# A change to a kernel

A Trainium2 kernel in Tile for eight cores. Each change is traced through the code before it is run; then its result is given, and at the end why.

## The inputs

From the reference program:

~~~python
kernel_name = 'mk_seq_preln_d1_jaxref_r4_e393f2'
~~~

The reference program's inputs, by name, type and shape, before any split over the cores:

~~~text
L0_attn_x: bfloat16 [32, 512, 256]
L0_attn_W_dq: bfloat16 [64, 256]
L0_attn_W_uq: bfloat16 [256, 64]
L0_attn_W_dkv: bfloat16 [64, 256]
L0_attn_W_uk: bfloat16 [256, 64]
L0_attn_W_uv: bfloat16 [256, 64]
L0_attn_W_o: bfloat16 [256, 256]
L0_ffn_weight: bfloat16 [256, 256]
L0_ffn_aux_weight1: bfloat16 [256, 256]
L0_ffn_aux_weight2: bfloat16 [256, 256]
L0_ffn_bias: bfloat16 [256]
~~~

## The kernel

This version passes the check below. Lines that stand in the diff are not repeated here, as marked.

~~~python
# ... lines 1 to 3 stand in the diff
AF = mybir.ActivationFunctionType
AX = mybir.AxisListType
F16, F32, BF16 = dt.float16, dt.float32, dt.bfloat16
NB, T, C, NH, HD, KVL = 4, 512, 256, 16, 16, 64
NEG = -60000.0
# ... lines 9 to 292 stand in the diff
~~~

## The check

Each version is built for the chip and then run in the instruction-level simulator with its race detector on. The run must end, and the outputs must be finite and agree with the reference within bounds. A version can fail by a data race, a semaphore race, a deadlock, NaN or inf, wrong values, a read of memory that it has not written, or a refusal by the build. The simulator fills memory that was never written with NaN and refuses most reads of bytes that still belong to an earlier tile. Tile gives a tile its slot at its first write; tiles of one tag take their slots in the order in which the code first writes them, while other ready work may be reordered; a deadlock over slots is found when the kernel is built. The race detector takes semaphore waits and drains, with what follows from them, as order. Queue order serves between TensorE's matmuls and transposes, except in the row-tile case below; on another engine it does not order a compute instruction's write after an earlier compute instruction's read, whatever the distance. It also counts as data races, when nothing orders them, two engines on one PSUM bank and 32-partition quadrant, reads included; two matmuls from different row tiles of one tiling mode into one bank and quadrant; and two Pool instructions in which different Q7 cores both read or both write the same 16 partitions, the cores being counted from each operand's start partition. A wait on an engine's compute instruction covers its earlier compute instructions. Most reads of SBUF or PSUM bytes last written under another tensor's name are refused, padding included.

## Change 1, to the kernel above

~~~diff
--- before.py
+++ after.py
@@ -1,3 +1,5 @@
+from collections import defaultdict
+from contextlib import ExitStack
 from concourse import mybir
 dt = mybir.dt
 ALU = mybir.AluOpType
@@ -9,284 +11,420 @@
 EPS = 1e-5
 def input_shard_spec():
     return {"L0_attn_x": (("core_a", "core_b", "hbm"), None, None)}
+LAG = 10
+NG = 6
+NQ = 4 * NB
 def kernel(tc, ins, outs):
+    with ExitStack() as es:
+        body(tc, ins, outs, es)
+def body(tc, ins, outs, es):
     nc = tc.nc
     out = outs[0]
     x = ins["L0_attn_x"]
-    with (
-        tc.sbuf_pool(name="cst", bufs=1) as cst,
-        tc.sbuf_pool(name="per", bufs=1) as per,
-        tc.sbuf_pool(name="wk", bufs=2) as wk,
-        tc.sbuf_pool(name="pt", bufs=3) as ptp,
-        tc.psum_pool(name="pmisc", bufs=2) as pmisc,
-        tc.psum_pool(name="psc", bufs=2) as psc,
-        tc.psum_pool(name="pst", bufs=2) as pst,
-    ):
-        xs = per.tile([128, NB, 4, C], BF16, name="xs")
-        for b in range(NB):
-            nc.sync.dma_start(out=xs[:, b], in_=x[b].rearrange("(j p) c -> p j c", p=128))
-        def load2(name, ap):
-            n, m = ap.shape
-            t = cst.tile([128, n // 128, m], BF16, name=name)
-            nc.scalar.dma_start(out=t[:], in_=ap.rearrange("(k p) m -> p k m", p=128))
-            return t
-        wdq = cst.tile([64, C], BF16, name="wdq")
-        nc.scalar.dma_start(out=wdq[:], in_=ins["L0_attn_W_dq"][:, :])
-        wuq = load2("wuq", ins["L0_attn_W_uq"])
-        wuk = load2("wuk", ins["L0_attn_W_uk"])
-        wdkv = cst.tile([64, C], BF16, name="wdkv")
-        nc.scalar.dma_start(out=wdkv[:], in_=ins["L0_attn_W_dkv"][:, :])
-        wuv = load2("wuv", ins["L0_attn_W_uv"])
-        wo = load2("wo", ins["L0_attn_W_o"])
-        w1 = load2("w1", ins["L0_ffn_weight"])
-        w2 = load2("w2", ins["L0_ffn_aux_weight1"])
-        w3 = load2("w3", ins["L0_ffn_aux_weight2"])
-        biast = cst.tile([128, C], BF16, name="biast")
-        nc.vector.memset(biast[:], 0.0)
-        nc.scalar.dma_start(out=biast[0:1, :], in_=ins["L0_ffn_bias"].rearrange("(o c) -> o c", o=1))
-        onesf = cst.tile([128, 512], F16, name="onesf")
-        nc.gpsimd.memset(onesf[:], 1.0)
-        ident = cst.tile([128, 128], F16, name="ident")
-        nc.gpsimd.affine_select(out=ident[:], in_=onesf[:, 0:128], pattern=[[1, 128]], base=0,
-                                channel_multiplier=-1, compare_op=ALU.is_equal, fill=0.0)
-        identb = cst.tile([128, 128], BF16, name="identb")
-        nc.vector.tensor_copy(out=identb[:], in_=ident[:])
-        bsel = cst.tile([128, 128], BF16, name="bsel")
-        nc.vector.memset(bsel[:], 0.0)
-        nc.vector.memset(bsel[0:1, :], 1.0)
-        zer = cst.tile([128, 512], F16, name="zer")
-        nc.vector.memset(zer[:], 0.0)
-        sel = cst.tile([128, 4, 128], F16, name="sel")
-        mskc = cst.tile([128, 4, 128], F16, name="mskc")
+    ET = mybir.EngineType
+    cst = es.enter_context(tc.sbuf_pool(name="cst", bufs=1))
+    per = es.enter_context(tc.sbuf_pool(name="per", bufs=1))
+    wk = es.enter_context(tc.sbuf_pool(name="wk", bufs=2))
+    ptp = es.enter_context(tc.sbuf_pool(name="pt", bufs=8))
+    psc = es.enter_context(tc.psum_pool(name="psc", bufs=2))
+    pst = es.enter_context(tc.psum_pool(name="pst", bufs=4))
+    es.enter_context(tc.manual_schedule(engines={ET.PE, ET.Activation, ET.DVE, ET.Pool, ET.SP}))
+    def pm(shape, dtype, name):
+        return pst.tile(shape, dtype, name=name, tag="b")
+    xs = per.tile([128, NB, 4, C], BF16, name="xs")
+    def load_x(b):
+        nc.sync.dma_start(out=xs[:, b], in_=x[b].rearrange("(j p) c -> p j c", p=128))
+    def load2(name, key):
+        ap = ins[key]
+        n, m = ap.shape
+        t = cst.tile([128, n // 128, m], BF16, name=name)
+        nc.sync.dma_start(out=t[:], in_=ap.rearrange("(k p) m -> p k m", p=128))
+        return t
+    wuq = load2("wuq", "L0_attn_W_uq")
+    wdq = cst.tile([64, C], BF16, name="wdq")
+    nc.sync.dma_start(out=wdq[:], in_=ins["L0_attn_W_dq"][:, :])
+    load_x(0)
+    wuk = load2("wuk", "L0_attn_W_uk")
+    wdkv = cst.tile([64, C], BF16, name="wdkv")
+    nc.sync.dma_start(out=wdkv[:], in_=ins["L0_attn_W_dkv"][:, :])
+    warm = cst.tile([128, 1], F32, name="warm")
+    nc.vector.memset(warm[:], 0.0)
+    nc.scalar.activation(out=warm[:], in_=warm[:], func=AF.Exp)
+    onesb = cst.tile([128, 128], BF16, name="onesb")
+    nc.vector.memset(onesb[:], 1.0)
+    onesf = cst.tile([128, 512], F16, name="onesf")
+    nc.vector.memset(onesf[:], 1.0)
+    negf = cst.tile([32, 512], F16, name="negf")
+    nc.vector.memset(negf[:], NEG)
+    zer = cst.tile([128, 32], F16, name="zer")
+    nc.vector.memset(zer[:], 0.0)
+    mhalf = cst.tile([128, 4], F32, name="mhalf")
+    nc.vector.memset(mhalf[:], -0.5)
+    bsel = cst.tile([128, 128], BF16, name="bsel")
+    nc.vector.memset(bsel[:], 0.0)
+    nc.vector.memset(bsel[0:1, :], 1.0)
+    biast = cst.tile([128, C], BF16, name="biast")
+    nc.vector.memset(biast[:], 0.0)
+    def select(out, in_, pattern, base, cm, op, fill):
+        nc.gpsimd.affine_select(out=out, in_=in_, pattern=pattern, base=base, channel_multiplier=cm,
+                                compare_op=op, fill=fill)
+    identb = cst.tile([128, 128], BF16, name="identb")
+    select(identb[:], onesb[:], [[1, 128]], 0, -1, ALU.is_equal, 0.0)
+    ident = cst.tile([128, 128], F16, name="ident")
+    select(ident[:], onesf[:, 0:128], [[1, 128]], 0, -1, ALU.is_equal, 0.0)
+    cq = cst.tile([32, 512], F16, name="cq")
+    ck = cst.tile([32, 512], F16, name="ck")
+    qPs = [per.tile([128, 4, T], F16, name=f"qP{u}") for u in range(2)]
+    kPs = [per.tile([128, 4, T], F16, name=f"kP{u}") for u in range(2)]
+    def code_rows(u):
+        for dst, src in ((qPs[u], cq), (kPs[u], ck)):
+            for r in range(4):
+                nc.sync.dma_start(out=dst[32 * r + 16:32 * r + 32],
+                                  in_=src[16:32, None, :].broadcast_to([16, 4, T]))
+    select(cq[:], onesf[0:32], [[1, 512]], 512, -32, ALU.is_ge, 0.0)
+    select(cq[:], cq[:], [[-1, 512]], -481, 32, ALU.is_ge, 0.0)
+    select(ck[:], negf[:], [[1, 512]], 480, -32, ALU.is_ge, 0.0)
+    select(ck[:], ck[:], [[0, 512]], -31, 1, ALU.not_equal, 1.0)
+    code_rows(0)
+    sel = cst.tile([128, 4, 128], F16, name="sel")
+    tri = cst.tile([128, 32], F16, name="tri")
+    triT = cst.tile([128, 32], F16, name="triT")
+    def fine_codes():
         for r in range(4):
             rs = slice(32 * r, 32 * r + 32)
-            nc.gpsimd.affine_select(out=sel[rs], in_=onesf[rs].rearrange("p (i t) -> p i t", i=4),
-                                    pattern=[[-32, 4], [1, 128]], base=0, channel_multiplier=-1,
-                                    compare_op=ALU.is_equal, fill=0.0)
-            nc.gpsimd.affine_select(out=mskc[rs], in_=zer[rs].rearrange("p (i t) -> p i t", i=4),
-                                    pattern=[[32, 4], [-1, 128]], base=0, channel_multiplier=1,
-                                    compare_op=ALU.is_ge, fill=NEG)
-        mskt = cst.tile([128, 4, 128], F16, name="mskt")
+            select(sel[rs], onesf[rs].rearrange("p (i t) -> p i t", i=4), [[-32, 4], [1, 128]], 0, -1,
+                   ALU.is_equal, 0.0)
+            select(tri[rs], zer[rs], [[-1, 32]], 0, 1, ALU.is_ge, NEG)
+    def fine_codes_t():
         for r in range(4):
             rs = slice(32 * r, 32 * r + 32)
-            nc.gpsimd.affine_select(out=mskt[rs], in_=zer[rs].rearrange("p (i t) -> p i t", i=4),
-                                    pattern=[[-32, 4], [1, 128]], base=0, channel_multiplier=-1,
-                                    compare_op=ALU.is_ge, fill=NEG)
-        onesrow = cst.tile([128, 1], F32, name="onesrow")
-        nc.vector.memset(onesrow[:], 0.0)
-        onec = cst.tile([128, 1], F32, name="onec")
-        nc.vector.memset(onec[:], 1.0)
-        for r in range(4):
-            rs = slice(32 * r, 32 * r + 32)
-            nc.gpsimd.affine_select(out=onesrow[rs], in_=onec[rs], pattern=[[1, 1]], base=16,
-                                    channel_multiplier=-1, compare_op=ALU.is_equal, fill=0.0)
-        mhalf = cst.tile([128, 4], F32, name="mhalf")
-        nc.vector.memset(mhalf[:], -0.5)
-        def pm(shape, dtype, name):
-            return pmisc.tile(shape, dtype, name=name, tag="m")
-        def transp(src, kin, name):
-            n = src.shape[2] // 128
-            t = cst.tile([128, n, kin * 128], BF16, name=name)
-            for a in range(n):
-                p = pm([128, kin, 128], BF16, "tp")
-                for k in range(kin):
-                    nc.tensor.transpose(p[:, k], src[:, k, a * 128:(a + 1) * 128], identb[:])
-                nc.vector.tensor_copy(out=t[:, a], in_=p[:].rearrange("p k m -> p (k m)"))
-            return t
-        wuqT = cst.tile([64, C], BF16, name="wuqT")
-        p = pm([64, 2, 128], BF16, "tp")
-        for k in range(2):
-            nc.tensor.transpose(p[:, k], wuq[:, k], identb[:])
-        nc.vector.tensor_copy(out=wuqT[:], in_=p[:].rearrange("p k m -> p (k m)"))
-        WQ = cst.tile([128, 2, NH, 32], F16, name="WQ")
-        WK = cst.tile([128, 2, NH, 32], F16, name="WK")
-        WV = cst.tile([128, 2, C], F16, name="WV")
-        nc.vector.memset(WQ[:], 0.0)
-        nc.vector.memset(WK[:], 0.0)
+            select(triT[rs], zer[rs], [[1, 32]], 0, -1, ALU.is_ge, NEG)
+    wuqT = cst.tile([64, C], BF16, name="wuqT")
+    WQ = cst.tile([128, 2, C], F16, name="WQ")
+    WK = cst.tile([128, 2, C], F16, name="WK")
+    WV = cst.tile([128, 2, C], F16, name="WV")
+    WF = cst.tile([128, 2, C], F16, name="WF")
+    AqT = cst.tile([128, 2, C], F16, name="AqT")
+    keffT = cst.tile([64, C], F16, name="keffT")
+    veff = cst.tile([64, C], F16, name="veff")
+    def transp2(src, dst):
+        p = pm([128, 2, 2, 128], BF16, "tp")
+        for a in range(2):
+            for k in range(2):
+                nc.tensor.transpose(p[:, a, k], src[:, k, a * 128:(a + 1) * 128], identb[:])
+        nc.scalar.copy(out=dst[:], in_=p[:].rearrange("p a k m -> p a (k m)"))
+    def two_halves(dst, lhs, rhs):
         p = pm([128, 2, C], F32, "wp")
         for k in range(2):
-            nc.tensor.matmul(p[:, k], lhsT=wdq[:, k * 128:(k + 1) * 128], rhs=wuqT[:], start=True, stop=True)
-        nc.vector.tensor_scalar(out=WQ[:, :, :, 0:16], in0=p[:].rearrange("p k (h d) -> p k h d", h=NH),
-                                scalar1=0.25, scalar2=None, op0=ALU.mult)
-        AqT = cst.tile([128, 2, C], F16, name="AqT")
-        p = pm([128, 2, C], F32, "wp")
-        for k in range(2):
-            nc.tensor.matmul(p[:, k], lhsT=wuqT[:, k * 128:(k + 1) * 128], rhs=wdq[:], start=True, stop=True)
-        nc.vector.tensor_copy(out=AqT[:], in_=p[:])
+            nc.tensor.matmul(p[:, k], lhsT=lhs[:, k * 128:(k + 1) * 128], rhs=rhs[:], start=True, stop=True)
+        return p
+    def contract(lhs, rhs):
         p = pm([64, C], F32, "wp")
         for k in range(2):
-            nc.tensor.matmul(p[:], lhsT=wuk[:, k], rhs=AqT[:, k], start=(k == 0), stop=(k == 1))
-        keffT = cst.tile([64, C], F16, name="keffT")
-        nc.vector.tensor_copy(out=keffT[:], in_=p[:])
+            nc.tensor.matmul(p[:], lhsT=lhs[:, k], rhs=rhs[:, k], start=(k == 0), stop=(k == 1))
+        return p
+    def full(lhs, rhs):
         p = pm([128, 2, C], F32, "wp")
+        for m in range(2):
+            for k in range(2):
+                nc.tensor.matmul(p[:, m], lhsT=lhs[:, k, m * 128:(m + 1) * 128], rhs=rhs[:, k],
+                                 start=(k == 0), stop=(k == 1))
+        return p
+    def ln_stats(src, j, mv, nm):
+        st = wk.tile([128, 6], F32, name="st" + nm)
+        nc.vector.bn_stats(out=st[:], in_=src[:, j])
+        nc.vector.bn_aggr(out=mv[:, j], in_=st[:])
+    def ln_rstd(mv, nm, js=slice(0, 4)):
+        rs = wk.tile([128, 4], F32, name="rs" + nm)
+        nc.gpsimd.tensor_scalar(out=rs[:, js], in0=mv[:, js, 1], scalar1=EPS, scalar2=None, op0=ALU.add)
+        nc.gpsimd.tensor_tensor(out=rs[:, js], in0=rs[:, js], in1=mhalf[:, js], op=ALU.pow)
+        return rs
+    def ln_apply(eng, xn, src, j, mv, rs):
+        eng.tensor_scalar(out=xn[:, j], in0=src[:, j], scalar1=mv[:, j, 0:1],
+                          scalar2=rs[:, j:j + 1], op0=ALU.subtract, op1=ALU.mult)
+    def ln_transpose(xn, xnT, copy):
+        pT = pm([128, 2, T], F16, "xT")
+        for j in range(4):
+            for k in range(2):
+                nc.tensor.transpose(pT[:, k, j * 128:(j + 1) * 128], xn[:, j, k * 128:(k + 1) * 128], ident[:])
+        copy(out=xnT[:], in_=pT[:])
+    state = {}
+    def a_alloc(b):
+        state[b] = dict(
+            qP=qPs[b % 2], kP=kPs[b % 2],
+            mv=wk.tile([128, 4, 2], F32, name="mv1"),
+            xn=wk.tile([128, 4, C], F16, name="xn1"),
+            xnT=wk.tile([128, 2, T], F16, name="xnT1"),
+            u={"q": wk.tile([128, 2, T], F16, name="qU"), "k": wk.tile([128, 2, T], F16, name="kU")},
+            V=wk.tile([128, 4, NH, 17], F16, name="V", bufs=3),
+            x2=wk.tile([128, 4, C], F32, name="x2", bufs=3),
+        )
+        nc.gpsimd.memset(state[b]["V"][:, :, :, 16:17], 1.0)
+        return state[b]
+    def a_proj(b, which, a, copy):
+        s = state[b]
+        u = s["u"][which]
+        dst = s["qP"] if which == "q" else s["kP"]
+        W = WQ if which == "q" else WK
+        p = pm([128, T], F32, "pj")
         for k in range(2):
-            nc.tensor.matmul(p[:, k], lhsT=wdkv[:, k * 128:(k + 1) * 128], rhs=keffT[:], start=True, stop=True)
-        nc.vector.tensor_copy(out=WK[:, :, :, 0:16], in_=p[:].rearrange("p k (h d) -> p k h d", h=NH))
-        woT = transp(wo, 2, "woT")
-        p = pm([64, C], F32, "wp")
-        for k in range(2):
-            nc.tensor.matmul(p[:], lhsT=wuv[:, k], rhs=woT[:, k], start=(k == 0), stop=(k == 1))
-        veff = cst.tile([64, C], F16, name="veff")
-        nc.vector.tensor_copy(out=veff[:], in_=p[:])
-        p = pm([128, 2, C], F32, "wp")
-        for k in range(2):
-            nc.tensor.matmul(p[:, k], lhsT=wdkv[:, k * 128:(k + 1) * 128], rhs=veff[:], start=True, stop=True)
-        nc.vector.tensor_copy(out=WV[:], in_=p[:])
-        def fold_ffn():
-            w1T = transp(w1, 2, "w1T")
-            W12T = cst.tile([128, 2, C], F16, name="W12T")
-            p = pm([128, 2, C], F32, "wp")
-            for m in range(2):
-                for k in range(2):
-                    nc.tensor.matmul(p[:, m], lhsT=w2[:, k, m * 128:(m + 1) * 128], rhs=w1T[:, k],
-                                     start=(k == 0), stop=(k == 1))
-            nc.vector.tensor_copy(out=W12T[:], in_=p[:])
-            WF = cst.tile([128, 2, C], F16, name="WF")
-            p = pm([128, 2, C], F32, "wp")
-            for m in range(2):
-                for k in range(2):
-                    nc.tensor.matmul(p[:, m], lhsT=W12T[:, k, m * 128:(m + 1) * 128], rhs=w3[:, k],
-                                     start=(k == 0), stop=(k == 1))
-            nc.vector.tensor_copy(out=WF[:], in_=p[:])
-            return WF
-        def layernorm(src, name):
-            st = wk.tile([128, 4, 6], F32, name="st" + name)
-            mv = wk.tile([128, 4, 2], F32, name="mv" + name)
+            nc.tensor.matmul(p[:], lhsT=W[:, k, a * 128:(a + 1) * 128], rhs=s["xnT"][:, k],
+                             start=(k == 0), stop=(k == 1))
+        copy(out=u[:, a], in_=p[:])
+        for q in range(2):
+            for r in range(4):
+                nc.sync.dma_start(out=dst[32 * r:32 * r + 16, 2 * a + q, :],
+                                  in_=u[64 * q + 16 * r:64 * q + 16 * r + 16, a, :])
+    def a_v(b, s2):
+        s = state[b]
+        p = pm([128, 2, C], F32, "pj")
+        for i in range(2):
+            st = 2 * s2 + i
+            for k in range(2):
+                nc.tensor.matmul(p[:, i], lhsT=s["xnT"][:, k, st * 128:(st + 1) * 128], rhs=WV[:, k],
+                                 start=(k == 0), stop=(k == 1))
+        nc.scalar.copy(out=s["V"][:, 2 * s2:2 * s2 + 2, :, 0:16], in_=p[:].rearrange("p s (h d) -> p s h d", h=NH))
+    def score(p, b, r, g, j):
+        qP, kP = state[b]["qP"], state[b]["kP"]
+        rs = slice(32 * r, 32 * r + 32)
+        kr = slice(32 * r, 32 * r + 31)
+        yield lambda: nc.tensor.matmul(p[:], lhsT=qP[kr, g, j * 128:(j + 1) * 128], rhs=kP[kr, g, 0:(j + 1) * 128],
+                                       start=True, stop=False, tile_position=(32 * r, 0))
+        for i in range(4):
+            c0 = j * 128 + 32 * i
+            yield lambda i=i, c0=c0: nc.tensor.matmul(p[:, c0:c0 + 32], lhsT=sel[rs, i], rhs=tri[rs],
+                                                      start=False, stop=(i == 3), tile_position=(32 * r, 0))
+    def reduce_max(out, in_):
+        nc.vector.tensor_reduce(out=out, in_=in_, axis=AX.X, op=ALU.max, negate=True)
+    def b_unit(n, k, nM):
+        b, g = divmod(n, 4)
+        p = psc.tile([128, 2, T], F32, name="sc")
+        if k < 4:
+            j, r0 = 3 - k // 2, 2 * (k % 2)
+            w = 128 * (j + 1)
+            ls = [list(score(p[:, h, 0:w], b, r0 + h, g, j)) for h in range(2)]
+            return ls, lambda: reduce_max(nM[:, r0:r0 + 2, j], p[:, :, 0:w])
+        r0 = 2 * (k % 2)
+        ls = [list(score(p[:, h, 0:256], b, r0 + h, g, 1)) + list(score(p[:, h, 256:384], b, r0 + h, g, 0))
+              for h in range(2)]
+        def fin():
+            reduce_max(nM[:, r0:r0 + 2, 1], p[:, :, 0:256])
+            reduce_max(nM[:, r0:r0 + 2, 0], p[:, :, 256:384])
+        return ls, fin
+    def b_finish(n, nM):
+        b, g = divmod(n, 4)
+        pT = pm([16, 128], F16, "mT")
+        nc.tensor.transpose(pT[:], nM[:].rearrange("p r j -> p (r j)"), ident[:])
+        mT = wk.tile([16, 128], F16, name="mTs")
+        nc.scalar.copy(out=mT[:], in_=pT[:])
+        for r in range(4):
+            nc.sync.dma_start(out=state[b]["qP"][32 * r + 31:32 * r + 32, g, :].rearrange("p (j t) -> p j t", j=4),
+                              in_=mT[4 * r:4 * r + 4, :])
+    UNITS = (((0, 0),), ((1, 0), (3, 384)), ((2, 0),))
+    def score_t(p, b, unit, r, g):
+        qP, kP = state[b]["qP"], state[b]["kP"]
+        rs = slice(32 * r, 32 * r + 32)
+        for i, off in unit:
+            w = T - i * 128
+            yield lambda i=i, off=off, w=w: nc.tensor.matmul(
+                p[:, off:off + w], lhsT=kP[rs, g, i * 128:(i + 1) * 128], rhs=qP[rs, g, i * 128:T],
+                start=True, stop=False, tile_position=(32 * r, 0))
+            for c in range(4):
+                c0 = off + 32 * c
+                yield lambda c=c, c0=c0: nc.tensor.matmul(
+                    p[:, c0:c0 + 32], lhsT=sel[rs, c], rhs=triT[rs],
+                    start=False, stop=(c == 3), tile_position=(32 * r, 0))
+    def c_unit(n, ui, r, heads):
+        b, g = divmod(n, 4)
+        unit = UNITS[ui]
+        p = pm([128, T], F32, "st")
+        tot = unit[-1][1] + T - unit[-1][0] * 128
+        e = ptp.tile([128, tot], F16, name=f"e{ui}")
+        for i, off in unit:
+            heads[r][i] = (e, off)
+        return list(score_t(p, b, unit, r, g)), lambda: nc.scalar.activation(out=e[:], in_=p[:, 0:tot], func=AF.Exp)
+    def pv(n, heads, po, rr):
+        b, g = divmod(n, 4)
+        V = state[b]["V"]
+        for r in rr:
             for j in range(4):
-                nc.vector.bn_stats(out=st[:, j], in_=src[:, j])
-                nc.vector.bn_aggr(out=mv[:, j], in_=st[:, j])
-            rs = wk.tile([128, 4], F32, name="rs" + name)
-            nm = wk.tile([128, 4], F32, name="nm" + name)
-            nc.gpsimd.tensor_scalar(out=rs[:], in0=mv[:, :, 1], scalar1=EPS, scalar2=None, op0=ALU.add)
-            nc.gpsimd.tensor_tensor(out=rs[:], in0=rs[:], in1=mhalf[:], op=ALU.pow)
-            nc.gpsimd.tensor_scalar(out=nm[:], in0=mv[:, :, 0], scalar1=-1.0, scalar2=None, op0=ALU.mult)
-            xn = wk.tile([128, 4, C], F16, name="xn" + name)
-            for j in range(4):
-                nc.gpsimd.tensor_scalar(out=xn[:, j], in0=src[:, j], scalar1=nm[:, j:j + 1],
-                                        scalar2=rs[:, j:j + 1], op0=ALU.add, op1=ALU.mult)
-            xnT = wk.tile([128, 2, T], F16, name="xnT" + name)
-            pT = pm([128, 2, T], F16, "xT")
-            for j in range(4):
-                for k in range(2):
-                    nc.tensor.transpose(pT[:, k, j * 128:(j + 1) * 128], xn[:, j, k * 128:(k + 1) * 128], ident[:])
-            nc.vector.tensor_copy(out=xnT[:], in_=pT[:])
-            return xnT
-        def stage_a(b):
-            xnT = layernorm(xs[:, b], "1")
-            qT = wk.tile([128, 4, T], F16, name="qT")
-            kT = wk.tile([128, 4, T], F16, name="kT")
-            for g in range(4):
-                p = pm([128, T], F32, "pj")
-                for k in range(2):
-                    nc.tensor.matmul(p[:], lhsT=WQ[:, k, 4 * g:4 * g + 4, :].rearrange("p h d -> p (h d)"),
-                                     rhs=xnT[:, k], start=(k == 0), stop=(k == 1))
-                nc.scalar.copy(out=qT[:, g], in_=p[:])
-                p = pm([128, T], F32, "pj")
-                for k in range(2):
-                    nc.tensor.matmul(p[:], lhsT=WK[:, k, 4 * g:4 * g + 4, :].rearrange("p h d -> p (h d)"),
-                                     rhs=xnT[:, k], start=(k == 0), stop=(k == 1))
-                nc.vector.tensor_scalar(out=kT[:, g], in0=p[:], scalar1=onesrow[:, 0:1], scalar2=None, op0=ALU.add)
-            V = wk.tile([128, 4, NH, 17], F16, name="V")
-            nc.gpsimd.memset(V[:, :, :, 16:17], 1.0)
-            for s2 in range(2):
-                p = pm([128, 2, C], F32, "pj")
-                for s in range(2):
-                    st = 2 * s2 + s
-                    for k in range(2):
-                        nc.tensor.matmul(p[:, s], lhsT=xnT[:, k, st * 128:(st + 1) * 128], rhs=WV[:, k],
-                                         start=(k == 0), stop=(k == 1))
-                nc.scalar.copy(out=V[:, 2 * s2:2 * s2 + 2, :, 0:16],
-                               in_=p[:].rearrange("p s (h d) -> p s h d", h=NH))
-            return qT, kT, V
-        def stage_b(qT, kT, g):
-            nM = wk.tile([128, 4, 4], F16, name="nM")
-            for j in range(4):
-                for r in range(4):
-                    n = (j + 1) * 128
-                    rs16 = slice(32 * r, 32 * r + 16)
-                    rs32 = slice(32 * r, 32 * r + 32)
-                    p = psc.tile([128, T], F32, name="sc")
-                    nc.tensor.matmul(p[:, 0:n], lhsT=qT[rs16, g, j * 128:(j + 1) * 128], rhs=kT[rs16, g, 0:n],
-                                     start=True, stop=False, tile_position=(32 * r, 0))
-                    for i in range(4):
-                        nc.tensor.matmul(p[:, j * 128 + 32 * i:n], lhsT=sel[rs32, i], rhs=mskc[rs32, i, 32 * i:128],
-                                         start=False, stop=(i == 3), tile_position=(32 * r, 0))
-                    nc.vector.tensor_reduce(out=nM[:, r, j:j + 1], in_=p[:, 0:n], axis=AX.X, op=ALU.max, negate=True)
-            pT = pm([16, 128], F16, "mT")
-            nc.tensor.transpose(pT[:], nM[:].rearrange("p r j -> p (r j)"), ident[:])
-            mT = wk.tile([16, 128], F16, name="mTs")
-            nc.scalar.copy(out=mT[:], in_=pT[:])
-            for r in range(4):
-                nc.sync.dma_start(out=qT[32 * r + 16:32 * r + 17, g, :].rearrange("p (j t) -> p j t", j=4),
-                                  in_=mT[4 * r:4 * r + 4, :])
-        def stage_c(qT, kT, V, g, y):
-            pts = []
-            for r2 in range(2):
-                row = []
-                for i in range(4):
-                    n = T - i * 128
-                    p = pst.tile([128, 2, T], F32, name="st")
-                    for rr in range(2):
-                        r = 2 * r2 + rr
-                        rs17 = slice(32 * r, 32 * r + 17)
-                        nc.tensor.matmul(p[:, rr, 0:n], lhsT=kT[rs17, g, i * 128:(i + 1) * 128],
-                                         rhs=qT[rs17, g, i * 128:T], start=True, stop=False,
-                                         tile_position=(32 * r, 0))
-                    for c in range(4):
-                        for rr in range(2):
-                            r = 2 * r2 + rr
-                            rs32 = slice(32 * r, 32 * r + 32)
-                            nc.tensor.matmul(p[:, rr, 0:32 * c + 32], lhsT=sel[rs32, c], rhs=mskt[rs32, c, 0:32 * c + 32],
-                                             start=False, stop=(c == 3), tile_position=(32 * r, 0))
-                    e = ptp.tile([128, 2, n], F16, name=f"e{i}")
-                    nc.scalar.activation(out=e[:], in_=p[:, :, 0:n], func=AF.Exp)
-                    row.append(e)
-                pts.append(row)
-            po = pm([128, 4, 4, 17], F32, "po")
-            for r in range(4):
-                for j in range(4):
-                    for i in range(j + 1):
-                        nc.tensor.matmul(po[:, j, r, :], lhsT=pts[r // 2][i][:, r % 2, (j - i) * 128:(j - i + 1) * 128],
-                                         rhs=V[:, i, 4 * g + r, :], start=(i == 0), stop=(i == j))
-            rec = wk.tile([128, 4, 4, 1], F32, name="rec")
-            nc.vector.reciprocal(out=rec[:], in_=po[:, :, :, 16:17])
-            nc.vector.tensor_tensor(out=y[:, :, 64 * g:64 * g + 64].rearrange("p j (h d) -> p j h d", h=4),
-                                    in0=po[:, :, :, 0:16], in1=rec[:].broadcast_to([128, 4, 4, 16]), op=ALU.mult)
-        def stage_d(b, y, WF):
-            x2 = wk.tile([128, 4, C], F32, name="x2")
-            for j in range(4):
-                nc.gpsimd.tensor_tensor(out=x2[:, j], in0=y[:, j], in1=xs[:, b, j], op=ALU.add)
-            xnT = layernorm(x2, "2")
-            ob = per.tile([128, 4, C], BF16, name=f"ob{b}")
-            th = wk.tile([128, 4, C], F16, name="th")
-            for s2 in range(2):
-                p = pm([128, 2, C], F32, "pj")
-                for s in range(2):
-                    j = 2 * s2 + s
-                    for k in range(2):
-                        nc.tensor.matmul(p[:, s], lhsT=xnT[:, k, j * 128:(j + 1) * 128], rhs=WF[:, k],
-                                         start=(k == 0), stop=False)
-                    nc.tensor.matmul(p[:, s], lhsT=bsel[:], rhs=biast[:], start=False, stop=True)
-                nc.scalar.activation(out=th[:, 2 * s2:2 * s2 + 2], in_=p[:], func=AF.Tanh)
-                for s in range(2):
-                    j = 2 * s2 + s
-                    nc.gpsimd.tensor_tensor(out=ob[:, j], in0=th[:, j], in1=x2[:, j], op=ALU.add)
-            every = per.tile([128, 8, 4 * C], BF16, name=f"every{b}")
-            with tc.collective(replica_groups=[list(range(8))], shared_outs=[every[:]], sems=1) as cc:
-                (recv,) = cc.sems
-                cc.remote_dma_broadcast_einops(every[:], ob[:].rearrange("p j c -> p (j c)"), remote_sem=recv,
-                                               repeat="R p f -> S p R f")
-                cc.wait_inc(recv, 16, acquire=[every[:]])
-            for r in range(8):
-                nc.sync.dma_start(out=out[NB * r + b].rearrange("(j p) c -> p j c", p=128),
-                                  in_=every[:, r].rearrange("p (j c) -> p j c", j=4))
-        WF = None
-        for b in range(NB):
-            qT, kT, V = stage_a(b)
-            y = wk.tile([128, 4, C], F32, name="y")
-            if b == 0:
-                WF = fold_ffn()
-            for g in range(4):
-                stage_b(qT, kT, g)
-                stage_c(qT, kT, V, g, y)
-            stage_d(b, y, WF)
+                for i in range(j + 1):
+                    e, off = heads[r][i]
+                    c0 = off + (j - i) * 128
+                    nc.tensor.matmul(po[:, j, r, :], lhsT=e[:, c0:c0 + 128], rhs=V[:, i, 4 * g + r, :],
+                                     start=(i == 0), stop=(i == j))
+    def pv_out(n, po, eng):
+        b, g = divmod(n, 4)
+        gs = slice(64 * g, 64 * g + 64)
+        rec = wk.tile([128, 4, 4, 1], F32, name="rec")
+        nc.vector.reciprocal(out=rec[:], in_=po[:, :, :, 16:17])
+        y = wk.tile([128, 4, 64], F32, name="y")
+        nc.vector.tensor_tensor(out=y[:].rearrange("p j (h d) -> p j h d", h=4),
+                                in0=po[:, :, :, 0:16], in1=rec[:].broadcast_to([128, 4, 4, 16]), op=ALU.mult)
+        eng.tensor_tensor(out=state[b]["x2"][:, :, gs], in0=y[:], in1=xs[:, b, :, gs], op=ALU.add)
+    def d_alloc(b):
+        state[b].update(
+            mv2=wk.tile([128, 4, 2], F32, name="mv2"),
+            xn2=wk.tile([128, 4, C], F16, name="xn2"),
+            xnT2=wk.tile([128, 2, T], F16, name="xnT2"),
+            th=wk.tile([128, 4, C], F16, name="th"),
+            ob=per.tile([128, 4, C], BF16, name=f"ob{b}"),
+        )
+    def d_ffn(b, s2, eng):
+        s = state[b]
+        p = pm([128, 2, C], F32, "pj")
+        for i in range(2):
+            j = 2 * s2 + i
+            for k in range(2):
+                nc.tensor.matmul(p[:, i], lhsT=s["xnT2"][:, k, j * 128:(j + 1) * 128], rhs=WF[:, k],
+                                 start=(k == 0), stop=False)
+            nc.tensor.matmul(p[:, i], lhsT=bsel[:], rhs=biast[:], start=False, stop=True)
+        sl = slice(2 * s2, 2 * s2 + 2)
+        nc.scalar.activation(out=s["th"][:, sl], in_=p[:], func=AF.Tanh)
+        eng.tensor_tensor(out=s["ob"][:, sl], in0=s["th"][:, sl], in1=s["x2"][:, sl], op=ALU.add)
+    def gather(b, js):
+        every = per.tile([128, 8, len(js) * C], BF16, name=f"every{b}_{js[0]}")
+        with tc.collective(replica_groups=[list(range(8))], shared_outs=[every[:]], sems=1) as cc:
+            (recv,) = cc.sems
+            cc.remote_dma_broadcast_einops(
+                every[:], state[b]["ob"][:, js[0]:js[-1] + 1].rearrange("p j c -> p (j c)"), remote_sem=recv,
+                repeat="R p f -> S p R f")
+            cc.wait_inc(recv, 16, acquire=[every[:]])
+        return every
+    def store(b, js, every):
+        for r in range(8):
+            nc.sync.dma_start(out=out[NB * r + b].rearrange("(j p) c -> p j c", p=128)[:, js[0]:js[-1] + 1],
+                              in_=every[:, r].rearrange("p (j c) -> p j c", j=len(js)))
+    s0 = a_alloc(0)
+    for j in range(4):
+        ln_stats(xs[:, 0], j, s0["mv"], "1")
+    rs = ln_rstd(s0["mv"], "1")
+    fine_codes()
+    for j in range(4):
+        ln_apply(nc.vector, s0["xn"], xs[:, 0], j, s0["mv"], rs)
+    p = pm([64, 2, 128], BF16, "tp")
+    for k in range(2):
+        nc.tensor.transpose(p[:, k], wuq[:, k], identb[:])
+    nc.scalar.copy(out=wuqT[:], in_=p[:].rearrange("p k m -> p (k m)"))
+    p = two_halves(AqT, wuqT, wdq)
+    nc.scalar.copy(out=AqT[:], in_=p[:])
+    p = two_halves(WQ, wdq, wuqT)
+    nc.scalar.mul(out=WQ[:], in_=p[:], mul=0.25)
+    p = contract(wuk, AqT)
+    nc.scalar.copy(out=keffT[:], in_=p[:])
+    ln_transpose(s0["xn"], s0["xnT"], nc.vector.tensor_copy)
+    p = two_halves(WK, wdkv, keffT)
+    nc.scalar.copy(out=WK[:], in_=p[:])
+    a_proj(0, "q", 0, nc.vector.tensor_copy)
+    a_proj(0, "k", 0, nc.scalar.copy)
+    a_proj(0, "q", 1, nc.vector.tensor_copy)
+    a_proj(0, "k", 1, nc.scalar.copy)
+    fine_codes_t()
+    wuv = load2("wuv", "L0_attn_W_uv")
+    wo = load2("wo", "L0_attn_W_o")
+    load_x(1)
+    w1 = load2("w1", "L0_ffn_weight")
+    w2 = load2("w2", "L0_ffn_aux_weight1")
+    w3 = load2("w3", "L0_ffn_aux_weight2")
+    nc.sync.dma_start(out=biast[0:1, :], in_=ins["L0_ffn_bias"].rearrange("(o c) -> o c", o=1))
+    code_rows(1)
+    load_x(2)
+    load_x(3)
+    fill = defaultdict(list)
+    def at(g, fn):
+        fill[g].append(fn)
+    woT = cst.tile([128, 2, C], BF16, name="woT")
+    w1T = cst.tile([128, 2, C], BF16, name="w1T")
+    W12T = cst.tile([128, 2, C], F16, name="W12T")
+    def evac(dst, mk):
+        p = mk()
+        nc.scalar.copy(out=dst[:], in_=p[:])
+    at(2, lambda: transp2(wo, woT))
+    at(3, lambda: evac(veff, lambda: contract(wuv, woT)))
+    at(4, lambda: evac(WV, lambda: two_halves(WV, wdkv, veff)))
+    at(5, lambda: a_v(0, 0))
+    at(6, lambda: a_v(0, 1))
+    at(7, lambda: transp2(w1, w1T))
+    at(8, lambda: evac(W12T, lambda: full(w2, w1T)))
+    at(9, lambda: evac(WF, lambda: full(W12T, w3)))
+    for b in range(1, NB):
+        g0 = 24 * (b - 1)
+        at(g0 + 2, lambda b=b: a_alloc(b))
+        for j in range(4):
+            at(g0 + 2 + j, lambda b=b, j=j: ln_stats(xs[:, b], j, state[b]["mv"], "1"))
+        at(g0 + 5, lambda b=b: state[b].update(rs=ln_rstd(state[b]["mv"], "1")))
+        for j in range(4):
+            at(g0 + 5, lambda b=b, j=j: ln_apply(nc.gpsimd, state[b]["xn"], xs[:, b], j, state[b]["mv"],
+                                                 state[b]["rs"]))
+        at(g0 + 9, lambda b=b: ln_transpose(state[b]["xn"], state[b]["xnT"], nc.scalar.copy))
+        for i, (which, a) in enumerate((("q", 0), ("k", 0), ("q", 1), ("k", 1))):
+            at(g0 + 11 + i + (1 if i > 1 else 0), lambda b=b, which=which, a=a: a_proj(b, which, a, nc.scalar.copy))
+        for s2 in range(2):
+            at(g0 + 18 + s2, lambda b=b, s2=s2: a_v(b, s2))
+    for b in range(NB - 1):
+        g0 = 24 * (b + 1) + LAG + 2
+        at(g0, lambda b=b: d_alloc(b))
+        for j in range(4):
+            at(g0 + 1 + j, lambda b=b, j=j: ln_stats(state[b]["x2"], j, state[b]["mv2"], "2"))
+        at(g0 + 4, lambda b=b: state[b].update(rs2=ln_rstd(state[b]["mv2"], "2")))
+        for j in range(4):
+            at(g0 + 4, lambda b=b, j=j: ln_apply(nc.gpsimd, state[b]["xn2"], state[b]["x2"], j, state[b]["mv2"],
+                                                 state[b]["rs2"]))
+        at(g0 + 8, lambda b=b: ln_transpose(state[b]["xn2"], state[b]["xnT2"], nc.scalar.copy))
+        for s2 in range(2):
+            at(g0 + 10 + s2, lambda b=b, s2=s2: d_ffn(b, s2, nc.gpsimd))
+        at(g0 + 12, lambda b=b: state[b].update(every=gather(b, range(4))))
+        at(g0 + 23 if b < NB - 2 else NG * NQ + LAG - 1, lambda b=b: store(b, range(4), state[b]["every"]))
+    nMs, heads = {}, {}
+    pos = {}
+    def pv_piece(n, half):
+        if half == 0:
+            pos[n] = pm([128, 4, 4, 17], F32, "po")
+        pv(n, heads[n], pos[n], (2 * half, 2 * half + 1))
+        if half == 1:
+            pv_out(n, pos[n], nc.gpsimd if n < NQ - 1 else nc.vector)
+    for n in range(NQ):
+        at(NG * n + NG, lambda n=n: b_finish(n, nMs[n]))
+        for half in range(2):
+            at(NG * n + LAG + NG + half, lambda n=n, half=half: pv_piece(n, half))
+    for gi in range(NG * NQ + LAG + 2):
+        lists, fins = [], []
+        if gi < NG * NQ:
+            n, k = divmod(gi, NG)
+            if k == 0:
+                nMs[n] = wk.tile([128, 4, 4], F16, name="nM")
+            ls, fin = b_unit(n, k, nMs[n])
+            lists += ls
+            fins.append(fin)
+        ci = gi - LAG
+        if 0 <= ci < NG * NQ:
+            n, k = divmod(ci, NG)
+            if k == 0:
+                heads[n] = [{} for _ in range(4)]
+            for r in ((2, 3) if k % 2 == 0 else (0, 1)):
+                l, fin = c_unit(n, k // 2, r, heads[n])
+                lists.append(l)
+                fins.append(fin)
+        while any(lists):
+            for l in lists:
+                if l:
+                    l.pop(0)()
+        for fin in fins:
+            fin()
+        for fn in fill[gi]:
+            fn()
+    b = NB - 1
+    s = state[b]
+    d_alloc(b)
+    for j in range(4):
+        ln_stats(s["x2"], j, s["mv2"], "2")
+    rs = ln_rstd(s["mv2"], "2")
+    for j in range(4):
+        ln_apply(nc.vector, s["xn2"], s["x2"], j, s["mv2"], rs)
+    ln_transpose(s["xn2"], s["xnT2"], nc.scalar.copy)
+    ev = []
+    for s2 in range(2):
+        d_ffn(b, s2, nc.vector)
+        ev.append(gather(b, range(2 * s2, 2 * s2 + 2)))
+    for s2 in range(2):
+        store(b, range(2 * s2, 2 * s2 + 2), ev[s2])
~~~

### Trace

1. Hunks, in order.
 - Imports `defaultdict` and `ExitStack`; adds `LAG = 10`, `NG = 6`, `NQ = 16`; splits `kernel` into a wrapper and `body`.
 - Pools: `psc` bufs=2 with tiles [128,2,512] F32, `pst` bufs=4 with one shared tag "b", `ptp` bufs=8; adds `tc.manual_schedule` over five engines.
 - Constants: one-hot block rows `cq`, coarse mask rows `ck`, fine masks `tri`/`triT`, permanent `qPs`/`kPs` pairs filled by DMA.
 - Projections become packed (`WQ`, `WK` of [128,2,C]), and DMAs spread them to 32-row heads.
 - Scores, max and transposed scores become units placed by the `gi` loop, PV and the FFN of the earlier batches by `fill[g]`; the last batch is gathered in two halves.

2. PSUM space. A `psc` tile is 2×512×4 = 4096 B, two banks, ×2 = 4 banks. The largest "b" tile is 2×256×4 = 2048 B (fp16 [128,2,512] is also 2048 B), ×4 = 4 banks. That is exactly 8. SBUF: `every` 3×16 KiB + 2×8 KiB = 64 KiB, `e` 8×2560 B = 20 KiB, `qP`/`kP` 16 KiB, `xs` and `ob` 16 KiB, and roughly 45 KiB of `wk` plus 20 KiB of constants. This is below 208 KiB.

3. Do the mask codes mean the right thing? First `cq` select keeps 1 where f ≥ 32(p−16); the second keeps f ≤ 32(p−16)+31, so row 16+m is one-hot for block m. `ck` keeps NEG where f ≥ 32(p−16)+32, all later blocks. Row 31 (block 15) has no later block, is zero, and becomes 1.0 by the `not_equal` select. So `score` with rows `32r:32r+31` loses no mask, and `score_t` with 32 rows adds 1·(−max). The fine part: `sel` has t = 32i+p; `tri` is NEG for f > p, `triT` for f < p. Both are causal in their orientation.

4. Head packing. `u[64q+16r : …, a]` goes to `dst[32r:32r+16, 2a+q]`: column 128a+64q+16r is head 8a+4q+r = 4g+r with g = 2a+q. This agrees with `V[:, i, 4*g + r]`. Rows 0–15 and 16–31 are all written before reads, rows 0–15 by `a_proj` and rows 16–31 for u=0 by `code_rows(0)` and for u=1 by `code_rows(1)` before the loop.

5. Reuse of `qPs[0]` by batch 2: batch 0's last transposed scores are n=3, gi 18+10..18+15 = 28..33; `a_proj(2)` starts at 24+11 = 35. For `qPs[1]`, the last is gi 57 and batch 3 writes from 59. The order of the trace is right, and Tile tracks write-after-read on these tiles. Row 31 is rewritten by `b_finish` at 6n+6, read from 6n+10.

6. Row tiles in one bank. `b_unit` puts head r0+h in bank h of its tile for every k; `c_unit` has one r per bank. Interleaving `lists` therefore never mixes row tiles inside a bank. A reused bank is separated by its reader: TensorE waits for the VectorE reduce or the ScalarE exp.

7. Accumulation bits. For k=4, `list(score(...,1)) + list(score(...,0))` finishes the j=1 group before the j=0 matmul with start=True clears the bank's bits; data remain, as the Trainium skill's PSUM page says `first_mm` clears bits and not data. Unit 1 of `UNITS` finishes (1,0) before (3,384). `pv` opens one group at a time. Every start=False mask matmul lands on columns its start matmul covered.

8. nM coverage: k=0,1 give j=3; k=2,3 give j=2; k=4,5 give j=1 and 0; both r pairs appear each time. The transpose puts (r,j) on row 4r+j, and `mT[4*r:4*r + 4]` lands as "p (j t)". All 16 columns are written before `b_finish`.

9. Can slots deadlock under a fixed order? All tiles but `po` are evacuated in the gi that fills them. `po` lives from gi 6n+16 to 6n+17. Between come two `st` tiles, then fills at gi ≡ 5 mod 6: `a_proj` at 24m+11 or `d_ffn` at 24m+23, never both; `b_finish` falls at gi ≡ 0. So at most three other "b" tiles come between, and a fourth would be needed to come round to `po`'s slot in rotation. The 4 slots suffice under either rotation or a free list. `psc` holds one tile per gi.

10. `e` tiles: each tag takes 4 per n with 8 slots; n+2 begins at gi 6n+22, and `pv` of n ends at 6n+17. `V` (bufs=3): batch 3's memset is at gi 50, batch 0's last PV at 35. `x2`: batch 0 is last read at gi 47, batch 3 first writes at 89. `nM`: bufs=2, n+2 at 6n+12 after its read at 6n+6.

11. Fill bounds. The loop ends at gi 107; `pv_piece(15,1)` sits at 90+17 = 107, `store(2)` at 105, `b_finish(15)` at 96. `x2` of batch b is complete at 24b+35, and its statistics start at 24b+37. `WV` is filled at gi 4, `a_v(0)` follows at 5 and 6, PV at 16. `WF` is ready at gi 9, first used at 46. Nothing is left unrun or read early.

12. Pool cores. `ident` reads `onesf[:, 0:128]` from partition 0, so partitions 32–63 by cores 2 and 3; `sel[rs]` with r=1 reads `onesf[32:64]` by cores 0 and 1. Is there order? The second `cq` select reads what the first wrote, a same-engine read-after-write that needs a semaphore wait, and the first `cq` select follows `ident`. A wait on it covers `ident`, and `sel` comes later. `zer` is read only with the same `rs` start. That closes the pair.

13. Closures: loop lambdas bind b, j, s2, n and half by default arguments; `b_unit` and `c_unit` return closures over their own frames. New dtypes follow legal paths: fp32 matmul PSUM, transposes into the input dtype, Pool only on SBUF, and −60000 fits fp16.

14. Collectives. Each `gather` has its own `every` name and its own recv, and sends before waiting. SP reaches `store` after the gather in the trace, the same on all cores, so no circle forms. How the builder treats a collective under `manual_schedule` does not stand in the printed lines; nor do the accepted forms of `nc.scalar.mul(..., mul=0.25)` and `src[16:32, None, :]`.

15. Weighing: no fault is found. The riskiest new access is `po` held across two steps in a four-slot tag; the offsets at gi ≡ 5 mod 6, with at most one filler tile, close it. The next is the `onesf` read by different Pool cores, closed by the in-place `select(cq[:], cq[:], ...)`. The forecast is that the version passes, with builder behaviour as the remaining doubt.

Verdict before the run: it passes the check (chance of passing: 77 in 100).

### Result

The version passed the check.

## Why change 1 passed

A near version deadlocked:

~~~text
concourse.bass_interp.DeadlockException: Deadlock detected!
Tile V_1346 (needed by I-1348, InstMemset from kernel.py::162) is waiting for a slot of tag 'V' (without tag= or offset=, a tile's tag is its name) of pool 'wk' (bufs=2); all of that tag's slots are held by V_182, V_383.
If the tiles on a line above must be live at the same time, raise bufs= for their tag or give some of them another tag.
Core 0, ins I-1487, InstTensorScalarPtr from kernel.py::139 deadlocked waiting for instruction I-1348, InstMemset from kernel.py::162 to start in instruction I-1487
[cut]
~~~

From that version to this one:

~~~diff
--- before.py
+++ after.py
@@ -157,6 +157,6 @@
             xnT=wk.tile([128, 2, T], F16, name="xnT1"),
             u={"q": wk.tile([128, 2, T], F16, name="qU"), "k": wk.tile([128, 2, T], F16, name="kU")},
-            V=wk.tile([128, 4, NH, 17], F16, name="V"),
-            x2=wk.tile([128, 4, C], F32, name="x2"),
+            V=wk.tile([128, 4, NH, 17], F16, name="V", bufs=3),
+            x2=wk.tile([128, 4, C], F32, name="x2", bufs=3),
         )
         nc.gpsimd.memset(state[b]["V"][:, :, :, 16:17], 1.0)
@@ -205,10 +205,11 @@
             ls = [list(score(p[:, h, 0:w], b, r0 + h, g, j)) for h in range(2)]
             return ls, lambda: reduce_max(nM[:, r0:r0 + 2, j], p[:, :, 0:w])
-        j = 5 - k
-        w = 128 * (j + 1)
-        ls = [sum((list(score(p[:, h, i * w:(i + 1) * w], b, 2 * h + i, g, j)) for i in range(2)), [])
+        r0 = 2 * (k % 2)
+        ls = [list(score(p[:, h, 0:256], b, r0 + h, g, 1)) + list(score(p[:, h, 256:384], b, r0 + h, g, 0))
               for h in range(2)]
-        return ls, lambda: reduce_max(nM[:, :, j].rearrange("p (h i) -> p h i", h=2),
-                                      p[:, :, 0:2 * w].rearrange("p h (i w) -> p h i w", i=2))
+        def fin():
+            reduce_max(nM[:, r0:r0 + 2, 1], p[:, :, 0:256])
+            reduce_max(nM[:, r0:r0 + 2, 0], p[:, :, 256:384])
+        return ls, fin
     def b_finish(n, nM):
         b, g = divmod(n, 4)
~~~

The easiest place to break was the slot of `V` under `manual_schedule`, where Pool runs in the order written. `a_alloc(2)` does its `memset` of `V` at gi 24+2 = 26, but batch 0's last PV is `pv_piece(3, 1)` at 6·3+17 = 35. With two slots, batch 2 would need batch 0's slot nine steps too early.

The near version's message shows this: `V_1346` waits at `InstMemset`, with both slots held by `V_182` and `V_383`. Behind that memset on Pool sits I-1487, an `InstTensorScalarPtr`. Counted back from the `memset` on line 162, line 139 is the `tensor_scalar` in `ln_rstd`, placed at gi 29 ahead of the `ln_apply` calls that write `xn`. The rest of the circle is read from the code, since the message is cut: TensorE reaches `ln_transpose` of batch 2 at gi 33 and needs that `xn`, while the PV that would free `V_182` comes later in TensorE's order.

`V=wk.tile([128, 4, NH, 17], F16, name="V", bufs=3)` breaks the circle. The reuse moves to batch 3's memset at gi 50, after 35. The rule is in the check's terms and the message: a tile gets its slot at its first write. The same hunk raises `x2`, but the message does not name it. By the schedule its first write in batch 2 is at gi 65, after batch 0's last read at 47, so two slots would suffice there (not run). The second hunk, in `b_unit`, is no part of this circle: it takes heads `2 * h` and `2 * h + 1`, two row tiles, out of one bank, which the check counts as a race; the message does not report it.

On a chip. No chip run of this version is shown, and a pass in the simulator leaves that open.

The trace in hindsight. Step 10 decided it: "batch 3's memset is at gi 50, batch 0's last PV at 35" recounts correctly (48+2 and 18+17). The final step instead ranked `po` riskiest; its slot count in step 9 holds, but the near version broke at `V`.

Step 2 is low in two rough sizes: "20 KiB of constants", which come to about 22 KiB, and "roughly 45 KiB of `wk`". The large tags of `wk` alone come to 49,536 B, about 48.4 KiB: 16,384 for `xn1`, `xnT1`, `qU` and `kU`, 6,528 for `V`, 12,288 for `x2`, 2,048 for `y`, and 12,288 for `xn2`, `xnT2` and `th`. The space conclusion stands.

Step 12 rested on an inferred wait between the two `cq` selects; the pass shows no reported race, not that this wait is the one. The pass settles step 14's doubts about the builder's acceptance of the collective, `mul=0.25` and the broadcast source.

To carry over. When a kernel is moved to a hand-fixed engine order with tiles allocated ahead for a later batch, compare the step of each tile's first write with the last uses of the earlier tiles of its tag, and count whether all of the tag's slots are still held at that step. If they are, check whether the engine that the write holds also feeds the use that would free a slot.
